# A change to a kernel

A Trainium2 kernel in Tile for eight cores. Each change is traced through the code before it is run; then its result is given, and at the end why.

## The inputs

From the reference program:

~~~python
kernel_name = 'mk_flamingo_gated_d1_seqx_r4_7b7fe6'
~~~

The reference program's inputs, by name, type and shape, before any split over the cores:

~~~text
x: bfloat16 [2, 1024, 256]
ctx_768: bfloat16 [2, 154, 192]
g_xattn: bfloat16 [1]
g_ffn: bfloat16 [1]
L0_xattn_Wq: bfloat16 [256, 1024]
L0_xattn_Wk: bfloat16 [192, 1024]
L0_xattn_Wv: bfloat16 [192, 1024]
L0_xattn_Wo: bfloat16 [1024, 256]
L0_xattn_bo: bfloat16 [256]
L0_ffn_ln_gamma: bfloat16 [256]
L0_ffn_ln_beta: bfloat16 [256]
L0_ffn_router_w: bfloat16 [8, 256]
L0_ffn_gate_up_w: bfloat16 [8, 1024, 256]
L0_ffn_down_w: bfloat16 [8, 256, 512]
~~~

## The kernel

This version passes the check below.

~~~python
import math
from concourse import dve_ops, mybir
from concourse.masks import make_identity, make_upper_triangular
AF = mybir.ActivationFunctionType
ALU = mybir.AluOpType
AX = mybir.AxisListType
BF = mybir.dt.bfloat16
F32 = mybir.dt.float32
I32 = mybir.dt.int32
ET = mybir.EngineType
GROUPS = [list(range(8))]
CORES = ("core_a", "core_b", "hbm")
def input_shard_spec():
    return {
        "x": ("core_a", ("core_b", "hbm"), None),
        "ctx_768": ("core_a", None, None),
        "L0_ffn_gate_up_w": (None, CORES, None),
        "L0_ffn_down_w": (None, CORES, None),
    }
def kernel(tc, ins, outs):
    nc = tc.nc
    out = outs[0]
    pe, act, dve, pool = nc.tensor, nc.scalar, nc.vector, nc.gpsimd
    with tc.sbuf_pool(name="sb", bufs=1) as sb, tc.sbuf_pool(name="wk", bufs=2) as wk, \
            tc.psum_pool(name="ps", bufs=1) as ps:
        def bank(dt=F32):
            return ps.tile([128, 512 if dt == F32 else 1024], dt, name="ps_a", tag="a", bufs=7)
        def half(dt=F32):
            return ps.tile([128, 256 if dt == F32 else 512], dt, name="ps_h", tag="a", bufs=7)
        x_sb = sb.tile([128, 2, 256], BF, name="x_sb")
        c_sb = sb.tile([77, 2, 192], BF, name="c_sb")
        wq = sb.tile([128, 2, 1024], BF, name="wq")
        wkk = sb.tile([96, 2, 1024], BF, name="wkk")
        wv = sb.tile([96, 2, 1024], BF, name="wv")
        wo = sb.tile([128, 8, 256], BF, name="wo")
        wg = sb.tile([128, 8, 256], BF, name="wg")
        wd = sb.tile([128, 2, 512], BF, name="wd")
        rw = sb.tile([8, 256], BF, name="rw")
        bob = sb.tile([128, 256], BF, name="bob")
        gab = sb.tile([128, 256], BF, name="gab")
        beb = sb.tile([128, 256], BF, name="beb")
        gg = sb.tile([128, 2], BF, name="gg")
        def row(name, n):
            return ins[name][:].rearrange("(o d) -> o d", o=1).to_broadcast([128, n])
        nc.sync.dma_start(out=x_sb[:], in_=ins["x"][0].rearrange("(t p) d -> p t d", p=128))
        nc.scalar.dma_start(out=c_sb[:], in_=ins["ctx_768"][0].rearrange("(c p) d -> p c d", p=77))
        nc.sync.dma_start(out=wkk[:], in_=ins["L0_xattn_Wk"][:, :].rearrange("(c p) d -> p c d", p=96))
        nc.scalar.dma_start(out=wq[:], in_=ins["L0_xattn_Wq"][:, :].rearrange("(c p) d -> p c d", p=128))
        nc.sync.dma_start(out=wg[:], in_=ins["L0_ffn_gate_up_w"][:, :, :].rearrange("e f d -> f e d"))
        nc.scalar.dma_start(out=wv[:], in_=ins["L0_xattn_Wv"][:, :].rearrange("(c p) d -> p c d", p=96))
        nc.sync.dma_start(out=wd[:], in_=ins["L0_ffn_down_w"][:, :, :].rearrange("(b e) d f -> (e d) b f", b=2))
        nc.sync.dma_start(out=wo[:], in_=ins["L0_xattn_Wo"][:, :].rearrange("(c p) d -> p c d", p=128))
        nc.sync.dma_start(out=gg[:, 0:1], in_=row("g_xattn", 1))
        nc.sync.dma_start(out=gg[:, 1:2], in_=row("g_ffn", 1))
        nc.sync.dma_start(out=bob[:], in_=row("L0_xattn_bo", 256))
        nc.sync.dma_start(out=rw[:], in_=ins["L0_ffn_router_w"][:, :])
        nc.sync.dma_start(out=gab[:], in_=row("L0_ffn_ln_gamma", 256))
        nc.sync.dma_start(out=beb[:], in_=row("L0_ffn_ln_beta", 256))
        every = [sb.tile([128, 8, 2, 384], BF, name=f"every{q}") for q in range(4)]
        sent = [sb.tile([128, 2, 384], BF, name=f"sent{q}") for q in range(4)]
        gat = [sb.tile([128, 8, 256], BF, name=f"gat{t}") for t in range(2)]
        of = out[:, :, :].rearrange("b (r t p) d -> t p (b r) d", r=4, t=2, p=128)
        cm = tc.collective(replica_groups=GROUPS, sems=6,
                           shared_outs=[e[:] for e in every] + [g[:] for g in gat])
        with cm as cc, tc.manual_schedule(engines={ET.PE, ET.Activation, ET.DVE, ET.Pool}):
            warm = sb.tile([128, 512], BF, name="warm")
            dve.memset(warm[:], 0.0)
            wact = sb.tile([128, 1], F32, name="wact")
            act.activation(wact[:], warm[:, 0:1], AF.Exp)
            ident = sb.tile([128, 128], BF, name="ident")
            make_identity(nc, ident[:])
            mhalf = sb.tile([128, 2], F32, name="mhalf")
            dve.memset(mhalf[:], -0.5)
            ctxT = sb.tile([96, 2, 160], BF, name="ctxT")
            dve.memset(ctxT[:, :, 154:160], 0.0)
            kT = sb.tile([128, 8, 160], BF, name="kT")
            dve.memset(kT[:, :, 154:160], 0.0)
            vA = sb.tile([128, 16, 65], BF, name="vA")
            dve.memset(vA[:, :, 64:65], 1.0)
            vR = sb.tile([128, 4, 65], BF, name="vR")
            dve.memset(vR[:, :, 64:65], 0.0)
            for j in range(4):
                dve.memset(vR[32 * j:32 * j + 26, :, 64:65], 1.0)
            onec = sb.tile([128, 1], BF, name="onec")
            dve.memset(onec[:], 1.0)
            fourc = sb.tile([128, 1], BF, name="fourc")
            dve.memset(fourc[:], 4.0)
            top2 = sb.tile([128, 2, 8], F32, name="top2")
            dve.memset(top2[:], 3e38)
            def busy(n):
                wm = bank()
                for i in range(n):
                    pe.matmul(wm[:], warm[:, 0:128], warm[:], start=True, stop=True)
            busy(6)
            st = sb.tile([128, 2, 6], F32, name="st0")
            mv = sb.tile([128, 2, 2], F32, name="mv0")
            for t in range(2):
                dve.bn_stats(out=st[:, t, :], in_=x_sb[:, t, :])
            for t in range(2):
                dve.bn_aggr(out=mv[:, t, :], in_=st[:, t, :])
            ve = sb.tile([128, 2], F32, name="ve0")
            dve.tensor_scalar(out=ve[:], in0=mv[:, :, 1], scalar1=1e-5, scalar2=None, op0=ALU.add)
            rs = sb.tile([128, 2], F32, name="rs0")
            pool.tensor_tensor(out=rs[:], in0=ve[:], in1=mhalf[:], op=ALU.pow)
            tp = half(BF)
            for c in range(2):
                for k in range(2):
                    pe.transpose(tp[0:96, k * 256 + c * 78:k * 256 + c * 78 + 77],
                                 c_sb[:, c, k * 96:(k + 1) * 96], ident[0:77, 0:77])
            for c in range(2):
                dve.tensor_copy(
                    out=ctxT[:, :, c * 77:c * 77 + 77],
                    in_=tp[0:96, 0:512].rearrange("p (k n) -> p k n", k=2)[:, :, c * 78:c * 78 + 77])
            busy(1)
            upper = sb.tile([128, 128], BF, name="upper")
            make_upper_triangular(nc, upper[:], val=1.0, diag=True)
            iota_f = sb.tile([128, 128], BF, name="iota_f")
            iota_i = sb.tile([128, 128], I32, name="iota_i")
            pool.iota(iota_i[:], pattern=[[1, 128]], base=1, channel_multiplier=0)
            pool.tensor_copy(out=iota_f[:], in_=iota_i[:])
            iota_p = sb.tile([128, 1], F32, name="iota_p")
            iota_j = sb.tile([128, 1], I32, name="iota_j")
            pool.iota(iota_j[:], pattern=[[1, 1]], base=1, channel_multiplier=1)
            pool.tensor_copy(out=iota_p[:], in_=iota_j[:])
            NH = 3
            xe_sb, hd_sb = [], []
            for i in range(NH):
                xe_sb.append(sb.tile([128, 2, 128], BF, name=f"xe{i}"))
                hd_sb.append(sb.tile([128, 128, 4], BF, name=f"hd{i}"))
                pool.memset(hd_sb[i][:], 0.0)
            def project_k(g):
                p_ = bank()
                n = min(3, 8 - 3 * g)
                for i in range(n):
                    p = 3 * g + i
                    for k in range(2):
                        pe.matmul(p_[:, i * 154:(i + 1) * 154], wkk[:, k, p * 128:(p + 1) * 128],
                                  ctxT[:, k, 0:154], start=(k == 0), stop=(k == 1))
                act.activation(kT[:, 3 * g:3 * g + n, 0:154],
                               p_[:, 0:n * 154].rearrange("p (a n) -> p a n", a=n), AF.Copy)
            xnT = sb.tile([128, 2, 256], BF, name="xnT")
            xn = sb.tile([128, 2, 256], BF, name="xn")
            qT = sb.tile([128, 8, 256], BF, name="qT")
            def project_q(t, g, on_act):
                ts = slice(t * 128, (t + 1) * 128)
                p_ = bank()
                for i in range(4):
                    p = 4 * g + i
                    for k in range(2):
                        pe.matmul(p_[:, i * 128:(i + 1) * 128], wq[:, k, p * 128:(p + 1) * 128],
                                  xnT[:, k, ts], start=(k == 0), stop=(k == 1))
                dst, src = qT[:, 4 * g:4 * g + 4, ts], p_[:].rearrange("p (a n) -> p a n", a=4)
                if on_act:
                    act.activation(dst, src, AF.Copy, scale=0.125)
                else:
                    dve.tensor_scalar(out=dst, in0=src, scalar1=0.125, scalar2=None, op0=ALU.mult)
            def project_v(hf):
                p_ = bank()
                for k in range(2):
                    pe.matmul(p_[:], ctxT[:, k, 0:128], wv[:, k, hf * 512:(hf + 1) * 512],
                              start=(k == 0), stop=(k == 1))
                dve.tensor_copy(out=vA[:, hf * 8:hf * 8 + 8, 0:64], in_=p_[:].rearrange("p (h c) -> p h c", h=8))
            def project_rest():
                p_ = bank()
                for hf in range(2):
                    for j in range(4):
                        c0 = hf * 512 + j * 128
                        for k in range(2):
                            pe.matmul(p_[32 * j:32 * j + 32, hf * 128:hf * 128 + 128], ctxT[:, k, 128:160],
                                      wv[:, k, c0:c0 + 128], start=(k == 0), stop=(k == 1))
                dve.tensor_copy(out=vR[:, :, 0:64], in_=p_[:, 0:256].rearrange("p (a c) -> p a c", a=4))
            def flip_gate_up(q, on_act):
                tp = half(BF)
                for i in range(2):
                    for k in range(2):
                        pe.transpose(tp[:, (2 * i + k) * 128:(2 * i + k + 1) * 128],
                                     wg[:, 2 * q + i, k * 128:(k + 1) * 128], ident[:])
                dst, src = sent[q][:, :, 0:256], tp[:, 0:512].rearrange("p (e n) -> p e n", e=2)
                if on_act:
                    act.activation(dst, src, AF.Copy)
                else:
                    dve.tensor_copy(out=dst, in_=src)
            def flip_down(b, on_act):
                tp = half(BF)
                for j in range(4):
                    pe.transpose(tp[:, j * 128:(j + 1) * 128], wd[:, b, j * 128:(j + 1) * 128], ident[:])
                tv = tp[:, 0:512].rearrange("p (j e d) -> p e j d", j=4, e=4)
                for q in range(2):
                    dst = sent[2 * b + q][:, :, 256:384].rearrange("p e (j d) -> p e j d", j=4)
                    if on_act:
                        act.activation(dst, tv[:, 2 * q:2 * q + 2], AF.Copy)
                    else:
                        dve.tensor_copy(out=dst, in_=tv[:, 2 * q:2 * q + 2])
            def send_weights(q):
                n = cc.remote_dma_broadcast_einops(every[q][:], sent[q][:], remote_sem=cc.sems[q],
                                                   repeat="R p e f -> S p R e f")
                cc.wait_inc(cc.sems[q], n, acquire=[every[q][:]])
            PTs = [sb.tile([128, 2, 2, 4, 128], BF, name=f"PT{t}") for t in range(2)]
            PRs = [sb.tile([128, 2, 2, 128], BF, name=f"PR{t}") for t in range(2)]
            def scores_rest(t):
                ts = slice(t * 128, (t + 1) * 128)
                R = [bank() for _ in range(2)]
                for p in range(8):
                    j, g2 = p % 4, p // 4
                    for s in range(2):
                        pe.matmul(R[s][32 * j:32 * j + 32, g2 * 128:(g2 + 1) * 128],
                                  kT[64 * s:64 * s + 64, p, 128:160], qT[64 * s:64 * s + 64, p, ts],
                                  start=True, stop=True)
                for s in range(2):
                    act.activation(PRs[t][:, s].rearrange("p a n -> p (a n)"), R[s][:, 0:256], AF.Exp)
            def scores(t, g2):
                ts = slice(t * 128, (t + 1) * 128)
                S = [bank() for _ in range(2)]
                for i in range(4):
                    p = 4 * g2 + i
                    for s in range(2):
                        pe.matmul(S[s][:, i * 128:(i + 1) * 128], kT[64 * s:64 * s + 64, p, 0:128],
                                  qT[64 * s:64 * s + 64, p, ts], start=True, stop=True)
                for s in range(2):
                    act.activation(PTs[t][:, g2, s].rearrange("p a n -> p (a n)"), S[s][:], AF.Exp)
            tg = sb.tile([128, 2], F32, name="tg")
            rT = sb.tile([128, 2, 8], BF, name="rT")
            xb = sb.tile([128, 2, 256], F32, name="xb")
            lb = sb.tile([128, 8], F32, name="lb")
            beT = sb.tile([128, 256], BF, name="beT")
            def small_vectors():
                tp = half(BF)
                for k in range(2):
                    pe.transpose(tp[:, k * 16:k * 16 + 8], rw[:, k * 128:(k + 1) * 128], ident[0:8, 0:8])
                tpv = tp[:, 0:32].rearrange("p (k n) -> p k n", k=2)
                dve.tensor_copy(out=rT[:], in_=tpv[:, :, 0:8])
                tp = half(BF)
                for k in range(2):
                    pe.transpose(tp[:, k * 128:(k + 1) * 128], beb[:, k * 128:(k + 1) * 128], ident[:])
                act.activation(beT[:], tp[:, 0:256], AF.Copy)
            def router_bias():
                B = half()
                for k in range(2):
                    pe.matmul(B[:, 0:8], beT[:, k * 128:(k + 1) * 128], rT[:, k, :], start=(k == 0), stop=(k == 1))
                act.activation(lb[:], B[:, 0:8], AF.Copy)
            bt = sb.tile([128, 256], F32, name="bt")
            def add_bias():
                pool.tensor_scalar(out=bt[:], in0=bob[:], scalar1=tg[:, 0:1], scalar2=None, op0=ALU.mult)
                for t in range(2):
                    pool.tensor_tensor(out=xb[:, t, :], in0=bt[:], in1=x_sb[:, t, :], op=ALU.add)
            x1s = [sb.tile([128, 256], F32, name=f"x1_{t}") for t in range(2)]
            ons = [sb.tile([128, 16, 64], BF, name=f"on{t}") for t in range(2)]
            oTs = [sb.tile([128, 8, 128], BF, name=f"oT{t}") for t in range(2)]
            rcs = sb.tile([128, 2, 16], F32, name="rcs")
            def attend(t):
                on, oT, rc = ons[t], oTs[t], rcs[:, t]
                onf = on[:].rearrange("p h c -> p (h c)")
                on5 = on[:].rearrange("p (g j s) c -> p g j s c", g=2, j=4)
                for j in range(4):
                    O = bank()
                    for i in range(4):
                        g, s = divmod(i, 2)
                        pe.matmul(O[:, i * 65:i * 65 + 65], PTs[t][:, g, s, j, :], vA[:, 8 * g + 2 * j + s, :],
                                  start=(i == 0), stop=False, skip_group_check=True)
                    for i in range(4):
                        g, s = divmod(i, 2)
                        pe.matmul(O[:, i * 65:i * 65 + 65], PRs[t][32 * j:32 * j + 32, s, g, :],
                                  vR[32 * j:32 * j + 32, i, :], start=False, stop=(i == 3), skip_group_check=True)
                    yield
                    Ov = O[:, 0:260].rearrange("p (g s c) -> p g s c", g=2, s=2)
                    dve.reciprocal(out=rc[:, 4 * j:4 * j + 4].rearrange("p (g s) -> p g s", g=2), in_=Ov[:, :, :, 64])
                    if t == 1 and j % 2 == 0:
                        for i in range(4):
                            act.activation(on5[:, i // 2, j, i % 2], O[:, i * 65:i * 65 + 64], AF.Copy,
                                           scale=rc[:, 4 * j + i:4 * j + i + 1])
                        yield
                        continue
                    dve.tensor_tensor(out=on5[:, :, j], in0=Ov[:, :, :, 0:64],
                                      in1=rc[:, 4 * j:4 * j + 4].rearrange("p (g s) -> p g s", g=2)[:, :, :, None]
                                      .to_broadcast([128, 2, 2, 64]), op=ALU.mult)
                    yield
                for hf in range(2):
                    tp = half(BF)
                    for c in range(4):
                        c4 = 4 * hf + c
                        pe.transpose(tp[:, c * 128:(c + 1) * 128], onf[:, c4 * 128:(c4 + 1) * 128], ident[:])
                    if t == 1 and hf == 0:
                        act.activation(oT[:, 4 * hf:4 * hf + 4].rearrange("p a n -> p (a n)"), tp[:, 0:512], AF.Copy)
                    else:
                        dve.tensor_copy(out=oT[:, 4 * hf:4 * hf + 4].rearrange("p a n -> p (a n)"), in_=tp[:, 0:512])
                    yield
            xf = sb.tile([128, 2, 256], BF, name="xf")
            xg = sb.tile([128, 2, 256], BF, name="xg")
            xgT = sb.tile([128, 2, 256], BF, name="xgT")
            xz = sb.tile([128, 2, 256], F32, name="xz")
            st1 = sb.tile([128, 2, 6], F32, name="st1")
            mv1 = sb.tile([128, 2, 2], F32, name="mv1")
            ve1 = sb.tile([128, 2, 2], F32, name="ve1")
            rr = sb.tile([128, 2, 2], F32, name="rr")
            lc = sb.tile([128, 2, 8], F32, name="lc")
            top = sb.tile([128, 2, 8], F32, name="top")
            nm = sb.tile([128, 2], F32, name="nm")
            ex = sb.tile([128, 2, 8], F32, name="ex")
            sm = sb.tile([128, 2], F32, name="sm")
            rest = sb.tile([128, 2, 8], F32, name="rest")
            mask = sb.tile([128, 2, 8], BF, name="mask")
            pos = sb.tile([128, 2, 8], F32, name="pos")
            posb = sb.tile([128, 2, 8], BF, name="posb")
            pr = sb.tile([128, 2, 8], F32, name="pr")
            cnt = sb.tile([1, 24], I32, name="cnt")
            ST = sb.tile([128, 2, 8, 128], BF, name="ST")
            flat = "p t e -> p (t e)"
            def logits(t, do, f32_bank=None, b16_bank=None):
                W = half() if f32_bank is None else f32_bank
                for c in range(8):
                    do(pe, lambda: pe.matmul(W[:, 0:256], oTs[t][:, c, :], wo[:, c, :], start=(c == 0), stop=(c == 7)))
                yield
                x1 = x1s[t]
                do(dve, lambda: dve.scalar_tensor_tensor(out=x1[:], in0=W[:, 0:256], scalar=tg[:, 0:1],
                                                         in1=xb[:, t, :], op0=ALU.mult, op1=ALU.add))
                do(dve, lambda: dve.bn_stats(out=st1[:, t], in_=x1[:]))
                do(dve, lambda: dve.bn_aggr(out=mv1[:, t], in_=st1[:, t]))
                do(dve, lambda: dve.scalar_tensor_tensor(out=xg[:, t], in0=x1[:], scalar=mv1[:, t, 0:1], in1=gab[:],
                                                         op0=ALU.subtract, op1=ALU.mult))
                do(dve, lambda: dve.tensor_scalar(out=ve1[:, t, 0:1], in0=mv1[:, t, 1:2], scalar1=1e-5, scalar2=None,
                                                  op0=ALU.add))
                do(dve, lambda: dve.tensor_scalar(out=ve1[:, t, 1:2], in0=mv1[:, t, 1:2], scalar1=1.0 + 1e-5,
                                                  scalar2=1e-10, op0=ALU.mult, op1=ALU.add))
                do(pool, lambda: pool.tensor_tensor(out=rr[:, t], in0=ve1[:, t], in1=mhalf[:], op=ALU.pow))
                yield
                tp = half(BF) if b16_bank is None else b16_bank
                for k in range(2):
                    do(pe, lambda: pe.transpose(tp[:, k * 128:(k + 1) * 128], xg[:, t, k * 128:(k + 1) * 128], ident[:]))
                yield
                do(dve, lambda: dve.tensor_copy(out=xgT[:, t], in_=tp[:, 0:256]))
                yield
                L = half() if f32_bank is None else f32_bank
                for k in range(2):
                    do(pe, lambda: pe.matmul(L[:, 0:8], xgT[:, t, k * 128:(k + 1) * 128], rT[:, k, :], start=(k == 0),
                                             stop=(k == 1)))
                yield
                do(dve, lambda: dve.scalar_tensor_tensor(out=lc[:, t], in0=L[:, 0:8], scalar=rr[:, t, 1:2], in1=lb[:],
                                                         op0=ALU.mult, op1=ALU.add))
                yield
            flags = [sb.tile([1, 1], I32, name=f"flag{t}") for t in range(2)]
            def check_range(t):
                cl = wk.tile([128, 16], F32, name="cl")
                gd = wk.tile([128, 16], BF, name="gd")
                dve.tensor_scalar(out=cl[:], in0=rcs[:, t], scalar1=1e-30, scalar2=1e20, op0=ALU.max, op1=ALU.min)
                yield
                dve.tensor_tensor(out=gd[:], in0=cl[:], in1=rcs[:, t], op=ALU.is_equal)
                yield
                F = half()
                pe.matmul(F[0:1, 0:16], onec[:], gd[:], start=True, stop=True)
                yield
                dve.tensor_reduce(out=flags[t][:], in_=F[0:1, 0:16], axis=AX.X, op=ALU.min)
                yield
            sP = sb.tile([128, 2, 160], BF, name="sP")
            sT = sb.tile([128, 2, 256], BF, name="sT")
            sm3 = sb.tile([128, 6], F32, name="sm3")
            def attend_less_max(t):
                order = tc.alloc_semaphore(f"order{t}")
                slow = ps.tile([128, 512], F32, name="ps_y", tag="y", bufs=1)
                slow_b = ps.tile([128, 1024], BF, name="ps_yb", tag="a", bufs=7)
                done, last = [0], [None]
                def then(eng, ins_of):
                    if last[0] is not None and last[0][0] is not eng or eng is not pe:
                        if last[0] is not None:
                            last[0][1].then_inc(order, 1)
                            done[0] += 1
                            eng.wait_ge(order, done[0])
                    last[0] = (eng, ins_of())
                with tc.tile_critical(name=f"slow{t}"):
                    for p in range(8):
                        ts, j = slice(t * 128, (t + 1) * 128), p % 4
                        rows = slice(32 * j, 32 * j + 26)
                        for s in range(2):
                            then(pe, lambda: pe.matmul(slow[:, s * 154:s * 154 + 154], qT[64 * s:64 * s + 64, p, ts],
                                                       kT[64 * s:64 * s + 64, p, 0:154], start=True, stop=True))
                        then(dve, lambda: dve.tensor_reduce(out=sm3[:, 0:2], axis=AX.X, op=ALU.max,
                                                            in_=slow[:, 0:308].rearrange("p (s k) -> p s k", s=2)))
                        then(dve, lambda: dve.tensor_scalar(out=sm3[:, 2:4], in0=sm3[:, 0:2], scalar1=-1.0,
                                                            scalar2=None, op0=ALU.mult))
                        for s in range(2):
                            then(act, lambda: act.activation(sP[:, s, 0:154], slow[:, s * 154:s * 154 + 154], AF.Exp,
                                                             bias=sm3[:, 2 + s:3 + s]))
                        for s in range(2):
                            then(pe, lambda: pe.transpose(slow_b[:, s * 128:s * 128 + 128], sP[:, s, 0:128], ident[:]))
                            then(pe, lambda: pe.transpose(slow_b[rows, 256 + s * 128:384 + s * 128], sP[:, s, 128:154],
                                                          ident[:]))
                        then(dve, lambda: dve.tensor_copy(out=sT[:, 0, :], in_=slow_b[:, 0:256]))
                        then(dve, lambda: dve.tensor_copy(out=sT[rows, 1, :], in_=slow_b[rows, 256:512]))
                        for s in range(2):
                            o = slow[:, 320 + 65 * s:385 + 65 * s]
                            then(pe, lambda: pe.matmul(o, sT[:, 0, s * 128:s * 128 + 128], vA[:, 2 * p + s, :],
                                                       start=True, stop=False))
                            then(pe, lambda: pe.matmul(o, sT[rows, 1, s * 128:s * 128 + 128],
                                                       vR[rows, p // 4 * 2 + s, :], start=False, stop=True))
                        ov = slow[:, 320:450].rearrange("p (s c) -> p s c", s=2)
                        then(dve, lambda: dve.reciprocal(out=sm3[:, 4:6], in_=ov[:, :, 64]))
                        then(dve, lambda: dve.tensor_tensor(
                            out=ons[t][:, 2 * p:2 * p + 2, :], in0=ov[:, :, 0:64],
                            in1=sm3[:, 4:6][:, :, None].to_broadcast([128, 2, 64]), op=ALU.mult))
                    onf = ons[t][:].rearrange("p h c -> p (h c)")
                    for c in range(8):
                        then(pe, lambda: pe.transpose(slow_b[:, c * 128:c * 128 + 128], onf[:, c * 128:c * 128 + 128],
                                                      ident[:]))
                    then(dve, lambda: dve.tensor_copy(out=oTs[t][:].rearrange("p a n -> p (a n)"), in_=slow_b[:]))
                    for _ in logits(t, then, slow, slow_b):
                        pass
            def fall_back(t):
                good = nc.values_load(flags[t][0:1, 0:1], min_val=0, max_val=128,
                                      skip_runtime_bounds_check_because="a count of at most 128 tokens")
                with tc.If(good < 128):
                    attend_less_max(t)
            def choose():
                lcf = lc[:].rearrange(flat)
                dve.tensor_scalar(out=lcf, in0=lcf, scalar1=10000.0, scalar2=-10000.0, op0=ALU.min, op1=ALU.max)
                for t in range(2):
                    dve.max(out=top[:, t], in_=lc[:, t])
                dve.tensor_copy(out=top2[:, :, 0:2], in_=top[:, :, 0:2])
                dve.tensor_scalar(out=nm[:], in0=top[:, :, 0], scalar1=-1.0, scalar2=None, op0=ALU.mult)
                for t in range(2):
                    dve.match_replace(out=rest[:, t], in_to_replace=top2[:, t], in_values=lc[:, t], imm_value=-1e30)
                dve.tensor_scalar(out=mask[:].rearrange(flat), in0=rest[:].rearrange(flat), scalar1=-1e20, scalar2=None,
                                  op0=ALU.is_lt)
                for t in range(2):
                    act.activation(ex[:, t], lc[:, t], AF.Exp, bias=nm[:, t:t + 1], accum_out=sm[:, t:t + 1])
                C = half()
                for t in range(2):
                    pe.matmul(C[0:1, 0:8], onec[:], mask[:, t], start=(t == 0), stop=(t == 1))
                for t in range(2):
                    pe.matmul(C[0:1, 8:16], fourc[:], mask[:, t], start=(t == 0), stop=(t == 1))
                pe.matmul(C[:, 16:24], upper[:], mask[:, 0], start=True, stop=True)
                pe.matmul(C[:, 24:32], upper[:], mask[:, 1], start=True, stop=False)
                pe.matmul(C[:, 24:32], onec[:].to_broadcast([128, 128]), mask[:, 0], start=False, stop=True)
                dve.tensor_scalar(out=cnt[:, 0:8], in0=C[0:1, 0:8], scalar1=1.0, scalar2=128.0, op0=ALU.max, op1=ALU.min)
                dve.tensor_scalar(out=cnt[:, 8:16], in0=C[0:1, 8:16], scalar1=4.0, scalar2=512.0, op0=ALU.max, op1=ALU.min)
                dve.tensor_tensor(out=pos[:].rearrange(flat), in0=C[:, 16:32], in1=mask[:].rearrange(flat), op=ALU.mult)
                yield
                dve.tensor_scalar(out=sm[:], in0=sm[:], scalar1=1e-8, scalar2=None, op0=ALU.add)
                dve.tensor_copy(out=posb[:].rearrange(flat), in_=pos[:].rearrange(flat))
                dve.reciprocal(out=sm[:], in_=sm[:])
                dve.tensor_tensor(out=pr[:], in0=ex[:], in1=sm[:][:, :, None].to_broadcast([128, 2, 8]), op=ALU.mult)
                dve.tensor_scalar(out=pr[:].rearrange(flat), in0=pr[:].rearrange(flat), scalar1=1e-8, scalar2=1.0,
                                  op0=ALU.max, op1=ALU.min)
                yield
            def inverse(t):
                G = bank(BF)
                for e in range(8):
                    pe.transpose(G[:, e * 128:e * 128 + 128], posb[:, t, e:e + 1].to_broadcast([128, 128]), ident[:])
                yield
                for hb in range(2):
                    dve.tensor_scalar(out=ST[:, t, hb * 4:hb * 4 + 4, :].rearrange("p e n -> p (e n)"),
                                      in0=G[:, hb * 512:hb * 512 + 512], scalar1=iota_p[:], scalar2=None,
                                      op0=ALU.is_equal)
                    yield
            def full_norm(t):
                xs = wk.tile([128, 256], F32, name="xs")
                pool.tensor_scalar(out=xs[:], in0=xg[:, t], scalar1=rr[:, t, 1:2], scalar2=None, op0=ALU.mult)
                pool.tensor_tensor(out=xf[:, t], in0=xs[:], in1=beb[:], op=ALU.add)
            def skip_path(t):
                rz = wk.tile([128, 1], F32, name="rz")
                dve.tensor_scalar(out=rz[:], in0=rr[:, t, 0:1], scalar1=tg[:, 1:2], scalar2=None, op0=ALU.mult)
                tz = wk.tile([128, 256], F32, name="tz")
                dve.tensor_scalar(out=tz[:], in0=x1s[t][:], scalar1=mv1[:, t, 0:1], scalar2=rz[:],
                                  op0=ALU.subtract, op1=ALU.mult)
                pool.tensor_tensor(out=xz[:, t], in0=tz[:], in1=x1s[t][:], op=ALU.add)
            regs = {}
            kr = {(en, v): eng.to_reg(v) for en, eng, vs in
                  ((ET.PE, pe, (1, 4)), (ET.Activation, act, (1, 2, 4, 128)), (ET.DVE, dve, (1,))) for v in vs}
            def extents():
                for en, eng, c0, dims in (
                        (ET.PE, pe, 0, (((1, 0),), ((4, 0),))),
                        (ET.Activation, act, 0, (((1, 0), (128, 2)), ((1, 4), (4, 0)))),
                        (ET.DVE, dve, 8, (((1, 0),),))):
                    def shape(n):
                        return [(kr[en, st], kr[en, num] if num else n) for st, num in dim] + \
                            [(kr[en, 1], kr[en, 1])] * (4 - len(dim))
                    _, n = nc.values_load_multi_w_load_instructions(
                        cnt[0:1, c0:c0 + 8], [en], min_val=1, max_val=512,
                        skip_runtime_bounds_check_because="a count clamped to 1 ... 128 slots")
                    for k, dim in enumerate(dims):
                        srs = [eng.shape_register(8 * k + e) for e in range(8)]
                        for q in range(2):
                            eng.move_shape(srs[4 * q:4 * q + 4], [shape(n[e]) for e in range(4 * q, 4 * q + 4)])
                        regs[en, k] = srs
            Ps, ys = {}, {}
            def place(e):
                Ps[e] = P = wk.tile([128, 2, 128], BF, name="P", bufs=4)
                for t in range(2):
                    dve.tensor_scalar(out=P[:, t], in0=iota_f[:], scalar1=pos[:, t, e:e + 1], scalar2=pr[:, t, e:e + 1],
                                      op0=ALU.is_equal, op1=ALU.mult)
            def dispatch(e):
                rp, ra = regs[ET.PE, 0][e], regs[ET.Activation, 0][e]
                X = half()
                Xv = X[:].rearrange("p (k n) -> p k n", k=2)
                for k in range(2):
                    for t in range(2):
                        pe.matmul(Xv[:, k, :].shape_from_register(rp), xf[:, t, k * 128:(k + 1) * 128],
                                  Ps[e][:, t].shape_from_register(rp), start=(t == 0), stop=(t == 1),
                                  skip_group_check=True)
                act.activation(xe_sb[e % NH][:].shape_from_register(ra), Xv.shape_from_register(ra), AF.Copy)
            def gate_up(e):
                ev, o = every[e // 2], e % 2
                rp, rp4 = regs[ET.PE, 0][e], regs[ET.PE, 1][e]
                ra, rd = regs[ET.Activation, 1][e], regs[ET.DVE, 0][e]
                xe, hd = xe_sb[e % NH], hd_sb[e % NH]
                GU = [bank() for _ in range(2)]
                GUv = [g[:].rearrange("p (n j) -> p n j", j=4) for g in GU]
                sl = wk.tile([128, 128, 4], BF, name="sl", bufs=3)
                for g in range(2):
                    for j in range(4):
                        for k in range(2):
                            pe.matmul(GUv[g][:, :, j].shape_from_register(rp4),
                                      ev[:, 4 * g + j, o, k * 128:(k + 1) * 128],
                                      xe[:, k, :].shape_from_register(rp), start=(k == 0), stop=(k == 1),
                                      skip_group_check=True)
                    if g == 0:
                        act.activation(sl[:].shape_from_register(ra), GUv[0].shape_from_register(ra), AF.Silu)
                dve.custom_op(dve_ops.TENSOR_MUL_SAT, out=hd[:].rearrange("p n j -> p (n j)").shape_from_register(rd),
                              in0=GU[1][:].shape_from_register(rd),
                              in1=sl[:].rearrange("p n j -> p (n j)").shape_from_register(rd), s0=3.3e38, s1=-3.3e38)
            def down(e):
                ev, o = every[e // 2], e % 2
                y = half()
                for j in range(4):
                    pe.matmul(y[:], hd_sb[e % NH][:, :, j], ev[:, :, o, 256 + j * 32:288 + j * 32],
                              start=(j == 0), stop=(j == 3))
                ys[e] = wk.tile([128, 256], BF, name="ys", bufs=3)
                act.activation(ys[e][:], y[:], AF.Copy)
            def combine(e):
                if e == 0:
                    ys["Y"] = ps.tile([128, 512], F32, name="ps_y", tag="y", bufs=1)
                Y = ys["Y"]
                for t in range(2):
                    pe.matmul(Y[:, t * 256:t * 256 + 256], ST[:, t, e, :], ys[e][:], start=(e == 0 and t == 0),
                              stop=(e == 7), skip_group_check=True)
            def finish(t):
                rt = sb.tile([128, 256], BF, name=f"res{t}")
                dve.scalar_tensor_tensor(out=rt[:], in0=ys["Y"][:, t * 256:t * 256 + 256], scalar=tg[:, 1:2],
                                         in1=xz[:, t], op0=ALU.mult, op1=ALU.add)
                n = cc.remote_dma_broadcast_einops(gat[t][:], rt[:], remote_sem=cc.sems[4 + t],
                                                   repeat="R p f -> S p R f")
                cc.wait_inc(cc.sems[4 + t], n, acquire=[gat[t][:]])
                (nc.sync, nc.scalar)[t].dma_start(out=of[t], in_=gat[t][:])
            for t in range(2):
                dve.tensor_scalar(out=xn[:, t, :], in0=x_sb[:, t, :], scalar1=mv[:, t, 0:1], scalar2=rs[:, t:t + 1],
                                  op0=ALU.subtract, op1=ALU.mult)
            project_k(0)
            project_k(1)
            tp = half(BF)
            for t in range(2):
                for k in range(2):
                    pe.transpose(tp[:, (2 * k + t) * 128:(2 * k + t + 1) * 128], xn[:, t, k * 128:(k + 1) * 128], ident[:])
            dve.tensor_copy(out=xnT[:].rearrange("p k n -> p (k n)"), in_=tp[:])
            project_k(2)
            busy(2)
            project_q(0, 0, True)
            project_q(0, 1, True)
            flip_gate_up(0, False)
            flip_gate_up(1, False)
            busy(1)
            scores_rest(0)
            scores(0, 0)
            project_v(0)
            flip_down(0, False)
            send_weights(0)
            send_weights(1)
            project_v(1)
            scores(0, 1)
            project_rest()
            project_q(1, 0, True)
            act.activation(tg[:], gg[:], AF.Tanh)
            project_q(1, 1, False)
            a0, a1 = attend(0), attend(1)
            def now(eng, ins_of):
                return ins_of()
            g0, g1 = logits(0, now), logits(1, now)
            k0, k1, ch = check_range(0), check_range(1), choose()
            def go(g, n=1):
                for _ in range(n):
                    next(g, None)
            go(a0, 3)
            add_bias()
            scores_rest(1)
            scores(1, 0)
            go(a0, 4)
            scores(1, 1)
            go(a0, 2)
            small_vectors()
            go(a0)
            go(k0, 2)
            go(a1)
            go(g0)
            go(a1, 2)
            go(k0)
            go(g0)
            go(k0)
            flip_gate_up(2, True)
            flip_down(1, True)
            send_weights(2)
            go(a1, 2)
            router_bias()
            go(g0)
            go(a1, 2)
            go(g0, 2)
            go(a1)
            go(g0)
            full_norm(0)
            go(a1, 2)
            go(k1, 2)
            fall_back(0)
            flip_gate_up(3, True)
            send_weights(3)
            go(g1)
            go(k1)
            go(g1)
            go(k1)
            go(g1, 4)
            fall_back(1)
            full_norm(1)
            go(ch)
            act.activation(wact[:], warm[:, 0:1], AF.Silu)
            extents()
            go(ch)
            i0, i1 = inverse(0), inverse(1)
            place(0)
            go(i0)
            go(i1)
            dispatch(0)
            place(1)
            dispatch(1)
            go(i0)
            gate_up(0)
            place(2)
            go(i1)
            dispatch(2)
            go(i0)
            gate_up(1)
            go(i1)
            for e in range(8):
                if e + 3 < 8:
                    place(e + 3)
                if e + 2 < 8:
                    gate_up(e + 2)
                if e + 3 < 8:
                    dispatch(e + 3)
                down(e)
                if e:
                    combine(e - 1)
                if e == 2:
                    skip_path(0)
                    skip_path(1)
            combine(7)
            finish(0)
            finish(1)
~~~

## The check

Each version is built for the chip and then run in the instruction-level simulator with its race detector on. The run must end, and the outputs must be finite and agree with the reference within bounds. A version can fail by a data race, a semaphore race, a deadlock, NaN or inf, wrong values, a read of memory that it has not written, or a refusal by the build. The simulator fills memory that was never written with NaN and refuses most reads of bytes that still belong to an earlier tile. Tile gives a tile its slot at its first write; tiles of one tag take their slots in the order in which the code first writes them, while other ready work may be reordered; a deadlock over slots is found when the kernel is built.

## Change 1, to the kernel above

~~~diff
--- before.py
+++ after.py
@@ -292,6 +292,7 @@
             mv1 = sb.tile([128, 2, 2], F32, name="mv1")
             ve1 = sb.tile([128, 2, 2], F32, name="ve1")
             rr = sb.tile([128, 2, 2], F32, name="rr")
+            su = sb.tile([128, 2], F32, name="su")
             lc = sb.tile([128, 2, 8], F32, name="lc")
             top = sb.tile([128, 2, 8], F32, name="top")
             nm = sb.tile([128, 2], F32, name="nm")
@@ -305,37 +306,37 @@
             cnt = sb.tile([1, 24], I32, name="cnt")
             ST = sb.tile([128, 2, 8, 128], BF, name="ST")
             flat = "p t e -> p (t e)"
-            def logits(t, do, f32_bank=None, b16_bank=None):
-                W = half() if f32_bank is None else f32_bank
+            Ws = {}
+            def project_out(t, do):
                 for c in range(8):
-                    do(pe, lambda: pe.matmul(W[:, 0:256], oTs[t][:, c, :], wo[:, c, :], start=(c == 0), stop=(c == 7)))
-                yield
+                    do(pe, lambda: pe.matmul(Ws[t][:, 0:256], oTs[t][:, c, :], wo[:, c, :], start=(c == 0), stop=(c == 7)))
+            def logits(t):
+                W = Ws[t]
                 x1 = x1s[t]
-                do(dve, lambda: dve.scalar_tensor_tensor(out=x1[:], in0=W[:, 0:256], scalar=tg[:, 0:1],
-                                                         in1=xb[:, t, :], op0=ALU.mult, op1=ALU.add))
-                do(dve, lambda: dve.bn_stats(out=st1[:, t], in_=x1[:]))
-                do(dve, lambda: dve.bn_aggr(out=mv1[:, t], in_=st1[:, t]))
-                do(dve, lambda: dve.scalar_tensor_tensor(out=xg[:, t], in0=x1[:], scalar=mv1[:, t, 0:1], in1=gab[:],
-                                                         op0=ALU.subtract, op1=ALU.mult))
-                do(dve, lambda: dve.tensor_scalar(out=ve1[:, t, 0:1], in0=mv1[:, t, 1:2], scalar1=1e-5, scalar2=None,
-                                                  op0=ALU.add))
-                do(dve, lambda: dve.tensor_scalar(out=ve1[:, t, 1:2], in0=mv1[:, t, 1:2], scalar1=1.0 + 1e-5,
-                                                  scalar2=1e-10, op0=ALU.mult, op1=ALU.add))
-                do(pool, lambda: pool.tensor_tensor(out=rr[:, t], in0=ve1[:, t], in1=mhalf[:], op=ALU.pow))
-                yield
-                tp = half(BF) if b16_bank is None else b16_bank
-                for k in range(2):
-                    do(pe, lambda: pe.transpose(tp[:, k * 128:(k + 1) * 128], xg[:, t, k * 128:(k + 1) * 128], ident[:]))
-                yield
-                do(dve, lambda: dve.tensor_copy(out=xgT[:, t], in_=tp[:, 0:256]))
-                yield
-                L = half() if f32_bank is None else f32_bank
-                for k in range(2):
-                    do(pe, lambda: pe.matmul(L[:, 0:8], xgT[:, t, k * 128:(k + 1) * 128], rT[:, k, :], start=(k == 0),
-                                             stop=(k == 1)))
-                yield
-                do(dve, lambda: dve.scalar_tensor_tensor(out=lc[:, t], in0=L[:, 0:8], scalar=rr[:, t, 1:2], in1=lb[:],
-                                                         op0=ALU.mult, op1=ALU.add))
+                dve.scalar_tensor_tensor(out=x1[:], in0=W[:, 0:256], scalar=tg[:, 0:1], in1=xb[:, t, :],
+                                         op0=ALU.mult, op1=ALU.add, accum_out=su[:, t:t + 1])
+                dve.tensor_scalar(out=su[:, t:t + 1], in0=su[:, t:t + 1], scalar1=1.0 / 256, scalar2=None, op0=ALU.mult)
+                dve.scalar_tensor_tensor(out=xg[:, t], in0=x1[:], scalar=su[:, t:t + 1], in1=gab[:],
+                                         op0=ALU.subtract, op1=ALU.mult)
+                dve.bn_stats(out=st1[:, t], in_=x1[:])
+                yield
+                tp = half(BF)
+                for k in range(2):
+                    pe.transpose(tp[:, k * 128:(k + 1) * 128], xg[:, t, k * 128:(k + 1) * 128], ident[:])
+                yield
+                dve.bn_aggr(out=mv1[:, t], in_=st1[:, t])
+                dve.tensor_copy(out=xgT[:, t], in_=tp[:, 0:256])
+                dve.tensor_scalar(out=ve1[:, t, 0:1], in0=mv1[:, t, 1:2], scalar1=1e-5, scalar2=None, op0=ALU.add)
+                dve.tensor_scalar(out=ve1[:, t, 1:2], in0=mv1[:, t, 1:2], scalar1=1.0 + 1e-5, scalar2=1e-10,
+                                  op0=ALU.mult, op1=ALU.add)
+                pool.tensor_tensor(out=rr[:, t], in0=ve1[:, t], in1=mhalf[:], op=ALU.pow)
+                yield
+                L = half()
+                for k in range(2):
+                    pe.matmul(L[:, 0:8], xgT[:, t, k * 128:(k + 1) * 128], rT[:, k, :], start=(k == 0), stop=(k == 1))
+                yield
+                dve.scalar_tensor_tensor(out=lc[:, t], in0=L[:, 0:8], scalar=rr[:, t, 1:2], in1=lb[:],
+                                         op0=ALU.mult, op1=ALU.add)
                 yield
             flags = [sb.tile([1, 1], I32, name=f"flag{t}") for t in range(2)]
             def check_range(t):
@@ -401,13 +402,13 @@
                         then(pe, lambda: pe.transpose(slow_b[:, c * 128:c * 128 + 128], onf[:, c * 128:c * 128 + 128],
                                                       ident[:]))
                     then(dve, lambda: dve.tensor_copy(out=oTs[t][:].rearrange("p a n -> p (a n)"), in_=slow_b[:]))
-                    for _ in logits(t, then, slow, slow_b):
-                        pass
+                    project_out(t, then)
             def fall_back(t):
                 good = nc.values_load(flags[t][0:1, 0:1], min_val=0, max_val=128,
                                       skip_runtime_bounds_check_because="a count of at most 128 tokens")
                 with tc.If(good < 128):
                     attend_less_max(t)
+            Cs = {}
             def choose():
                 lcf = lc[:].rearrange(flat)
                 dve.tensor_scalar(out=lcf, in0=lcf, scalar1=10000.0, scalar2=-10000.0, op0=ALU.min, op1=ALU.max)
@@ -421,6 +422,7 @@
                                   op0=ALU.is_lt)
                 for t in range(2):
                     act.activation(ex[:, t], lc[:, t], AF.Exp, bias=nm[:, t:t + 1], accum_out=sm[:, t:t + 1])
+                yield
                 C = half()
                 for t in range(2):
                     pe.matmul(C[0:1, 0:8], onec[:], mask[:, t], start=(t == 0), stop=(t == 1))
@@ -429,10 +431,10 @@
                 pe.matmul(C[:, 16:24], upper[:], mask[:, 0], start=True, stop=True)
                 pe.matmul(C[:, 24:32], upper[:], mask[:, 1], start=True, stop=False)
                 pe.matmul(C[:, 24:32], onec[:].to_broadcast([128, 128]), mask[:, 0], start=False, stop=True)
+                yield
                 dve.tensor_scalar(out=cnt[:, 0:8], in0=C[0:1, 0:8], scalar1=1.0, scalar2=128.0, op0=ALU.max, op1=ALU.min)
                 dve.tensor_scalar(out=cnt[:, 8:16], in0=C[0:1, 8:16], scalar1=4.0, scalar2=512.0, op0=ALU.max, op1=ALU.min)
                 dve.tensor_tensor(out=pos[:].rearrange(flat), in0=C[:, 16:32], in1=mask[:].rearrange(flat), op=ALU.mult)
-                yield
                 dve.tensor_scalar(out=sm[:], in0=sm[:], scalar1=1e-8, scalar2=None, op0=ALU.add)
                 dve.tensor_copy(out=posb[:].rearrange(flat), in_=pos[:].rearrange(flat))
                 dve.reciprocal(out=sm[:], in_=sm[:])
@@ -458,17 +460,19 @@
                 rz = wk.tile([128, 1], F32, name="rz")
                 dve.tensor_scalar(out=rz[:], in0=rr[:, t, 0:1], scalar1=tg[:, 1:2], scalar2=None, op0=ALU.mult)
                 tz = wk.tile([128, 256], F32, name="tz")
-                dve.tensor_scalar(out=tz[:], in0=x1s[t][:], scalar1=mv1[:, t, 0:1], scalar2=rz[:],
+                dve.tensor_scalar(out=tz[:], in0=x1s[t][:], scalar1=su[:, t:t + 1], scalar2=rz[:],
                                   op0=ALU.subtract, op1=ALU.mult)
                 pool.tensor_tensor(out=xz[:, t], in0=tz[:], in1=x1s[t][:], op=ALU.add)
             regs = {}
             kr = {(en, v): eng.to_reg(v) for en, eng, vs in
                   ((ET.PE, pe, (1, 4)), (ET.Activation, act, (1, 2, 4, 128)), (ET.DVE, dve, (1,))) for v in vs}
-            def extents():
+            def extents(*of):
                 for en, eng, c0, dims in (
                         (ET.PE, pe, 0, (((1, 0),), ((4, 0),))),
                         (ET.Activation, act, 0, (((1, 0), (128, 2)), ((1, 4), (4, 0)))),
                         (ET.DVE, dve, 8, (((1, 0),),))):
+                    if en not in of:
+                        continue
                     def shape(n):
                         return [(kr[en, st], kr[en, num] if num else n) for st, num in dim] + \
                             [(kr[en, 1], kr[en, 1])] * (4 - len(dim))
@@ -571,60 +575,64 @@
             a0, a1 = attend(0), attend(1)
             def now(eng, ins_of):
                 return ins_of()
-            g0, g1 = logits(0, now), logits(1, now)
+            g0, g1 = logits(0), logits(1)
             k0, k1, ch = check_range(0), check_range(1), choose()
             def go(g, n=1):
                 for _ in range(n):
                     next(g, None)
+            def attended(t):
+                Ws[t] = half()
+                project_out(t, now)
+                fall_back(t)
             go(a0, 3)
             add_bias()
             scores_rest(1)
             scores(1, 0)
             go(a0, 4)
             scores(1, 1)
-            go(a0, 2)
-            small_vectors()
             go(a0)
             go(k0, 2)
+            go(a0)
+            go(k0, 2)
+            go(a0)
+            small_vectors()
             go(a1)
+            attended(0)
+            go(a1, 2)
             go(g0)
-            go(a1, 2)
-            go(k0)
-            go(g0)
-            go(k0)
             flip_gate_up(2, True)
             flip_down(1, True)
             send_weights(2)
             go(a1, 2)
             router_bias()
+            go(g0, 2)
+            go(a1, 2)
             go(g0)
-            go(a1, 2)
-            go(g0, 2)
+            go(k1, 2)
             go(a1)
             go(g0)
             full_norm(0)
-            go(a1, 2)
+            go(a1)
             go(k1, 2)
-            fall_back(0)
+            go(a1)
             flip_gate_up(3, True)
             send_weights(3)
+            attended(1)
+            busy(2)
+            go(g1, 4)
+            busy(3)
             go(g1)
-            go(k1)
-            go(g1)
-            go(k1)
-            go(g1, 4)
-            fall_back(1)
             full_norm(1)
             go(ch)
+            busy(2)
+            go(ch, 2)
             act.activation(wact[:], warm[:, 0:1], AF.Silu)
-            extents()
-            go(ch)
+            extents(ET.Activation, ET.PE)
             i0, i1 = inverse(0), inverse(1)
             place(0)
-            go(i0)
-            go(i1)
             dispatch(0)
             place(1)
+            extents(ET.DVE)
             dispatch(1)
             go(i0)
             gate_up(0)
@@ -633,6 +641,8 @@
             dispatch(2)
             go(i0)
             gate_up(1)
+            go(i1)
+            go(i0)
             go(i1)
             for e in range(8):
                 if e + 3 < 8:
~~~

### Trace

1. The diff, hunk by hunk.
- New SBUF tile `su` [128, 2] F32.
- `logits` loses `do` and its bank arguments. `project_out` writes `Ws[t]` (tag "a"). The mean now comes from `accum_out=su`, and `bn_aggr` moves to the third step.
- `attend_less_max` ends with `project_out(t, then)` and no longer runs the whole `logits`.
- `choose` yields before C, after C and at the end.
- `skip_path` reads `su` in place of `mv1`.
- `extents(*of)` filters engines.
- The driver is reordered: `attended(t)` allocates `Ws[t]`, projects and runs `fall_back(t)`. The `go` calls for a0, a1, k0, k1, g0, g1, ch, i0 and i1 move, and `busy` calls are added.

2. `su`. Who writes it before `xg` reads it? `accum_out=su[:, t:t + 1]` writes the row sum of x1, then `scalar1=1.0 / 256` scales it in place, then `xg` subtracts it. All are DVE accesses to a tracked tile. The Vector page of the Trainium skill warns that a [P,1] result used as the next scalar needs a wait; Tile tracks the read-after-write and emits one. 256 columns give the mean, so `skip_path`'s use agrees with the old `mv1[:, t, 0:1]`. x1 is F32 in SBUF, and only W is in PSUM, so the one-PSUM-input limit holds.

3. `logits` order. Step 1 is x1, su, xg and bn_stats; step 2 the transposes; step 3 bn_aggr, xgT, ve1 and rr; step 4 L; step 5 lc. `rr` on Pool reads `ve1` and `mhalf`, both SBUF. g0 advances 1, 3, 4, 5, and `full_norm(0)` follows 5. `router_bias()` comes before step 5, so `lb` exists; `small_vectors()` comes before `attended(0)`, so `rT` exists. g1 goes 4 then 1, then `full_norm(1)`. All closed by the counts.

4. The fall-back's shorter tail. Is the second write of `Ws[t]` ordered? The normal projection writes it on PE, then the critical section's PE matmuls write it again with `start=(c == 0)`, which clears the bank's bits and overwrites. `then` makes the first of them wait for the DVE copy into `oTs[t]`, since the last engine differs. c = 1..7 are PE after PE and need none. The logits DVE read follows the If as a tracked dependency. The lambda reads `Ws[t]` and `c` at call time, so late binding does not bite. No Pool step is left in the section, and the If still has flags as its only condition.

5. Slots of tag "a", 7 in all. At `attended(0)`, a1's first O is written but unread and `Ws[0]` is live; `slow_b` makes three. Earlier score banks are freed by their Exp reads, which precede in the code. At `attended(1)` a1 is finished, so fewer are held. `slow` uses tag "y", and "ps_y" for Y comes after both. No cycle appears.

6. `choose`. `go(ch)` ends after ex, `go(ch, 2)` passes C, cnt, pos, posb and pr. `extents(ET.Activation, ET.PE)` then has `cnt` columns 0..7, and `extents(ET.DVE)` has 8..15 before `gate_up(0)`, the first reader of `regs[ET.DVE, 0]`. `dispatch(0)` reads only PE and Activation registers. The parameter `of` hides the outer `of` only inside `extents`; `finish` still sees the output view.

7. `inverse` has three steps: G, half 0, half 1. i0: after dispatch(1) 1, after dispatch(2) 2, then 3. i1: 1 after place(2), 2 and 3 after gate_up(1). ST is full before `combine(0)`, which runs at e = 1.

8. a0 and k0. `attend` has two steps per j and two transposes, 10 in all: odd steps 1, 3, 5, 7 are matmuls for j = 0..3, even steps 2, 4, 6, 8 are reciprocals. `go(a0, 3)` and `go(a0, 4)` reach 7, and the next `go(a0)` reaches 8, writing `rc[:, 12:16]`. Only then `go(k0, 2)` reads `rcs[:, 0]`. The rest brings a0 to 10 and k0 to 4 before `attended(0)` loads `flags[0]`. Good.

9. a1 and k1. Does k1 also start after step 8? `go(a1)` gives 1; `go(a1, 2)` after `attended(0)` gives 3; `go(a1, 2)` after `send_weights(2)` gives 5; `go(a1, 2)` after `go(g0, 2)` gives 7. Step 6 is the j = 2 Activation branch, which yields once and continues, so it adds no step. Then come `go(g0)` and `go(k1, 2)`, and only afterwards `go(a1)` for 8. So k1's first instruction, `dve.tensor_scalar(out=cl[:], in0=rcs[:, t], ...)` with t = 1, reads all 16 columns while only 0..11 are written. Columns 12..15 come from `dve.reciprocal(out=rc[:, 4 * j:4 * j + 4]...)` at j = 3, issued later on the same DVE. The before-version ran `go(a1)` and `go(a1, 2)` to 10 ahead of `go(k1, 2)`.

10. Can anything else have filled `rcs[:, 1, 12:16]`? `rcs` is an `sb` tile with bufs=1; no memset touches it; `attend(0)` writes `rcs[:, 0]`; the slow path uses `sm3`. Nothing does. Tile tracks dependencies in traced order, so it sees a later write after a read and keeps that order. The bytes read are the NaN fill. The second k1 instruction, `is_equal` against `rcs[:, t]`, reads them again.

11. What follows if the run were to continue? NaN is not equal to anything, so columns 12..15 of `gd` would likely be 0, `flags[1]` below 128, and the slow path would be taken, which recomputes `ons[1]`. The output might then be finite and right, yet the read of unwritten memory comes earlier, and the check names it as a failure.

12. Remaining places. k1 reaches 4 and a1 reaches 10 before `attended(1)`, so `flags[1]` and `oTs[1]` exist there. `busy` banks are written only by PE and read by none. The forecast: the unwritten read of `rcs[:, 1, 12:16]` is met on every schedule, as the DVE order is fixed by dependency. The same bytes might be reported as NaN on the way, a less direct name for the same fault.

Verdict before the run: it reads memory that it has not written, or goes out of bounds (chance of passing: 7 in 100).

### Result

The version read memory that it had not written, or went out of bounds.

~~~text
concourse.bass_interp.WorkerFailure: Worker process crashed during simulation: 2 (exit code 1), 3 (exit code 1), 4 (exit code 1), 6 (exit code 1), 7 (exit code 1), 8 (exit code 1)
Worker 2 raised RuntimeError: Attempt to read data for sbuf tensor rcs_241 (id: 74) accessed memory that's partially uninitialized
(The other workers' errors are in this exception's `raised`, and on stderr.)
~~~

## Trying a fix

Step 9 found this fault: the first `go(k1, 2)` reads `rcs[:, 1]` after seven `a1` steps. The message's `rcs_241` is `rcs`, and "partially uninitialized" fits columns 12..15, which step 8 of `a1` writes. The repair must put that step first; swapping the two driver lines does so.

~~~diff
--- before.py
+++ after.py
@@ -609,6 +609,6 @@
             go(a1, 2)
             go(g0)
+            go(a1)
             go(k1, 2)
-            go(a1)
             go(g0)
             full_norm(0)
~~~

The eighth `a1` step now writes the last four reciprocals before `cl` and `gd` read all 16. `k1` still reaches 4 and `a1` reaches 10 before `attended(1)`. The two moved `k1` steps use no PSUM slot and the tile count stays the same. The main risk is a fault that the crash hid, in the new mean, the moved fall-back or the later driver order; their counts, recounted, hold. Chance of passing: 88 in 100.

The patched version passed the check.

The run confirms that the eighth `a1` step supplies the missing columns, and that nothing the crash hid fails this check; the patched version was not run on a chip. The swap cures the fault and gives up only the issue order in which the two range-check instructions came before the `j` = 3 reciprocals. They could also stand after the `go(a1)` that follows `full_norm(0)`, beside the second `go(k1, 2)`.

## Why change 1 failed

The rule, that every byte is written before it is read, comes from the check. Tile keeps the traced read-then-write order and cannot supply data that no earlier line wrote. The original kernel was protected by its driver order, which advanced `a1` to 10 before `go(k1, 2)`.

A chip would presumably read whatever bytes SBUF held, so `flags[1]` could rest on leftovers (not run).

The trace in hindsight. The forecast was right. Steps 9 and 10 decided it and hold. Step 11 rests on a guess about how the clamps and the comparison treat NaN; the failing run stopped before it, so that remains not run. The result settles step 12's doubt over the name of the fault: the message reports an uninitialized read. The patched version keeps the rearrangements of steps 2 to 8 and passed this check; whether its run entered the fall-back arm of step 4 is not printed.

To carry over. When generator calls are interleaved anew, count each generator's steps up to every consumer, and compare the columns that the consumer reads with those written by then; dependency tracking does not move a later write ahead of the read.
